# A change to a kernel

A Trainium2 kernel in raw Bass. Each change is traced through the code before it is run; then its result is given, and at the end why.

## The inputs

From the reference program:

~~~python
kernel_name = 'mk_flamingo_gated_d2_seqx_r4_02be8a'
~~~

The reference program's inputs, by name, type and shape:

~~~text
x: float32 [4, 512, 256]
ctx_1024: float32 [4, 64, 256]
g_xattn: float32 [2]
g_ffn: float32 [2]
L0_xattn_Wq: float32 [256, 256]
L0_xattn_Wk: float32 [256, 256]
L0_xattn_Wv: float32 [256, 256]
L0_xattn_Wo: float32 [256, 256]
L0_ffn_gate_w: float32 [8, 256]
L0_ffn_W1: float32 [8, 256, 1024]
L0_ffn_b1: float32 [8, 1024]
L0_ffn_W2: float32 [8, 1024, 256]
L0_ffn_b2: float32 [8, 256]
L0_ffn_sW1: float32 [256, 1024]
L0_ffn_sb1: float32 [1024]
L0_ffn_sW2: float32 [1024, 256]
L0_ffn_sb2: float32 [256]
L1_xattn_Wq: float32 [256, 256]
L1_xattn_bq: float32 [256]
L1_xattn_Wk: float32 [256, 256]
L1_xattn_bk: float32 [256]
L1_xattn_Wv: float32 [256, 256]
L1_xattn_bv: float32 [256]
L1_xattn_ln_gamma: float32 [256]
L1_xattn_ln_beta: float32 [256]
L1_ffn_Wr: float32 [256, 8]
L1_ffn_W1: float32 [8, 256, 1024]
L1_ffn_b1: float32 [8, 1024]
L1_ffn_W2: float32 [8, 1024, 256]
L1_ffn_b2: float32 [8, 256]
~~~

## The kernel

This version passes the check below. Parts that the changes do not touch are left out, as marked.

~~~python
from contextlib import ExitStack
import numpy as np
import concourse.bass as bass
from concourse import mybir
F32 = mybir.dt.float32
F16 = mybir.dt.float16
BF16 = mybir.dt.bfloat16
I32 = mybir.dt.int32
U8 = mybir.dt.uint8
ACT = mybir.ActivationFunctionType
ALU = mybir.AluOpType
AX = mybir.AxisListType.X
P = 128
B, S, D = 4, 512, 256
SC, H, DH = 64, 16, 16
E, F = 8, 1024
T = B * S
TT = T // P
TB = S // P
DC = D // P
FC = F // P
HP = H // 2
SHARED = E
ROUTED = (2 * T + E * (P - 1)) // P
W_SCALE = 64.0
ROW = 2 * D + 6
M_W2, M_DW, M_E1 = range(3)
EPS = 1e-5
SLOT = 4 * 2048
SRING = 4
RAW = 2
RAW1 = RAW + 4
def constants():
# ... lines 34 to 48 left out
    at, where = 0, {}
# ... lines 50 to 53 left out
CONST, WHERE = constants()
# ... lines 55 to 61 left out
def build(nc, a, const, out):
    with ExitStack() as ctx:
        def sb(name, shape, dt):
            return ctx.enter_context(nc.sbuf_tensor(name, shape, dt))
        def sem(name):
            return ctx.enter_context(nc.semaphore(name))
# ... lines 68 to 73 left out
        weights = sb("weights", [P, E + 1, SLOT], F16)
# ... lines 75 to 79 left out
        def cst(name):
            at, n = WHERE[name]
            return const_early[:, at:at + n] if at < EARLY else const_sb[:, at - EARLY:at - EARLY + n]
        ident = cst("ident")
# ... lines 84 to 88 left out
        gate_cols = sb("gate_cols", [P, 2, DC, E], F32)
# ... lines 90 to 127 left out
        work = sb("work", [P, 4096], F32)
        xln = work[:, 0:2048].rearrange("p (k t d) -> p k t d", k=2, t=TB)
        xlnT = work[:, 2048:4096].rearrange("p (k c s) -> p k c s", k=2, c=DC)
# ... lines 131 to 134 left out
        s_hid = work[:, 1024:2048].rearrange("p (k s) -> p k s", k=2)
        s_pair = work[:, 2048:4096].bitcast(F16).rearrange("p (k l s) -> p k l s", k=SRING, l=2)
        row_arena = sb("row_arena", [P, TT * ROW // 2], F32)
        rows_out = row_arena[:, :].bitcast(F16).rearrange("p (t r) -> p t r", t=TT)
        row_words = row_arena[:, :].bitcast(I32).rearrange("p (t r) -> p t r", t=TT)
        rows_meta = row_arena[:, :].rearrange("p (t r) -> p t r", t=TT)[:, :, D:D + 3]
        ctx_in = row_arena[:, 0:512].rearrange("p (t d) -> p t d", t=2)
        ctxT2 = row_arena[:, 1024:2048].rearrange("p (c b m) -> p c b m", c=DC, b=B)
        k_pair = row_arena[:, 2088:3112].bitcast(F16).rearrange("p (l c b m) -> p l c b m", l=2, c=DC, b=B)
        v_pair = row_arena[:, 3112:4136].bitcast(F16).rearrange("p (l b d) -> p l b d", l=2, b=B)
        x_pair = work[:, :].bitcast(F16).rearrange("p (b l c s) -> p b l c s", b=B, l=2, c=DC)
        att = weights[:, 6:8, :].rearrange("p e w -> p (e w)").bitcast(F32)
        prob_pair = att[:, 0:4096].bitcast(F16).rearrange("p (h l s) -> p h l s", h=HP, l=2)
        xln0 = work[:, 2048:4096].rearrange("p (k t d) -> p k t d", k=2, t=TB)
# ... lines 149 to 152 left out
        o_pair = [att[:, at:at + 1024].bitcast(F16).rearrange("p (l c s) -> p l c s", l=2, c=DC) for at in (7168, 5120)]
        pre = weights[:, 4:6, :].rearrange("p e w -> p (e w)").bitcast(F32)
# ... lines 155 to 163 left out
        few = weights[0:2 * E + 1 + E + DC, 3, :].bitcast(F32)[:, 0:F]
        FEW_B1, FEW_GATE, FEW_BQ = (0, E + 1), 2 * E + 1, 3 * E + 1
        few_count = [FEW_BQ + DC] + [FEW_BQ] * (DC - 1) + [FEW_GATE] * (FC - DC)
        kvm_out = att[:, 0:2048]
        kvb_out = att[:, 2048:3072]
        scratch = [weights[:, e, :].bitcast(F32) for e in (E - 1, SHARED)]
# ... lines 170 to 184 stand in the diff
        def turn_ps(s):
            return s_ps if s == 0 else tp_ps
        def normed(s):
            return xln0[:, s, :, :] if s < 2 else xln[:, s % 2, :, :]
        y_ps = bank[6:8]
        s_h_ps, s_y_ps = bank[0:2], bank[2:6]
# ... lines 191 to 197 stand in the diff
        g_ready = sem("g_ready")
        var_ready, rstd_ready = sem("var_ready"), sem("rstd_ready")
        dve_step = sem("dve_step")
        pe_setup, dve_setup, act_setup = sem("pe_setup"), sem("dve_setup"), sem("act_setup")
        kv_stored = sem("kv_stored")
        ln_done, tp_done, xlnT_ready, xlnT_used = sem("ln_done"), sem("tp_done"), sem("xlnT_ready"), sem("xlnT_used")
        x_hi, x_pair_ready = sem("x_hi"), sem("x_pair_ready")
        q_done, q_hi, q_ready = sem("q_done"), sem("q_hi"), sem("q_ready")
        score_done, prob_done, prob_hi = sem("score_done"), sem("prob_done"), sem("prob_hi")
        prob_lo = [sem(f"prob_lo{k}") for k in range(2)]
        o_done, o_hi, o_ready = sem("o_done"), sem("o_hi"), sem("o_ready")
        attended, beta_ready, beta_added = sem("attended"), sem("beta_ready"), sem("beta_added")
        proj_done, x_updated = sem("proj_done"), sem("x_updated")
# ... lines 211 to 216 stand in the diff
        rows_hi, rows_lo = sem("rows_hi"), sem("rows_lo")
        x_stored = [[sem(f"x_stored{n}_{b}") for b in range(B)] for n in range(2)]
        s_turned, s_xT_ready, s_up_done, s_gelu_done = sem("s_turned"), sem("s_xT_ready"), sem("s_up_done"), sem("s_gelu_done")
        s_hi_done, s_down_done = sem("s_hi_done"), sem("s_down_done")
        s_lo_done = sem("s_lo_done")
        s_biased, s_added = sem("s_biased"), sem("s_added")
        words_ready, hot_ready, table_done = (sem(n) for n in ("words_ready", "hot_ready", "table_done"))
        rows_stored = [sem(f"rows_stored{n}") for n in range(2)]
        b2_in = [sem(f"b2_in{n}") for n in range(2)]
        x_back = [sem(f"x_back{b}") for b in range(B)]
        out_stored = sem("out_stored")
        def per_layer(name):
            return [sem(f"{name}_{n}") for n in range(2)]
# ... lines 230 to 238 left out
        unit_count = [2 * 2 * (E + 1), 2 * 2 * E]
        def unit(n, u):
            e, m, half = u // 4, (u // 2) % 2, u % 2
            if n == 0:
                e = (SHARED, *range(E))[e]
            return e, m, half
        def split_to(n, u, low):
            e, m, half = unit(n, u)
            if m == 0:
                at = 2048 * low + 1024 * half
                return weights[:, e, at:at + 1024].rearrange("p (g d) -> p g d", d=D)
            at = 4096 + 2048 * half
            return weights[:, e, at:at + 2048].rearrange("p (f l d) -> p f l d", f=FC // 2, l=2)[:, :, low, :]
        def unit_no(n, u):
# ... lines 253 to 276 stand in the diff
            eng.wait_ge(split_lo[0], len(halves) - pools)
            if pools:
                eng.wait_ge(split_lo[1], pools)
        class BlockAddress:
            def __init__(self, name, at, count, stationary):
                self.reg = nc.tensor.alloc_register(name)
                self.start = weights_at + (2 * (count - 1) if stationary else 0)
                self.at, self.count = 2 * at, count
            def point(self, expert_at):
                nc.tensor.reg_alu(self.reg, expert_at, self.start + self.at, ALU.add)
            def block(self, count=None):
                value = bass.RuntimeValue.of_register_unchecked(
                    self.reg, min_val=self.start + self.at, max_val=self.start + self.at + 2 * SLOT * (E - 1),
                    guaranteed_mod_val=0, out_of_modulus=2)
                return weight_bytes[:, bass.ds(value - self.start, 2 * (count or self.count))].bitcast(F16)
        def tile_loop(eng, n, body):
            assert ROUTED % 2 == 1
# ... lines 294 to 305 left out
            return nc.s_assert_within(e, 0, E - 1, skip_runtime_bounds_check_because="route() clamps the experts to 0 .. E - 1")
        ATTENTION_SPLITS = 4 * 4
        def attention_splits(b, h):
# ... lines 309 to 315 stand in the diff
            return [ATTENTION_SPLITS + i for i, m in enumerate(shared_split_blocks) if first <= m < end]
        def attend0_src(w):
            return a[("L0_xattn_Wq", "L0_xattn_Wk", "L0_xattn_Wv", "L0_xattn_Wo", "L1_xattn_Wq", "L1_xattn_Wk",
                      "L1_xattn_Wv")[w]]
        x_rows = a["x"].rearrange("b s d -> (b s) d")
        def batch_of(rows, b):
            return rows[b * S:(b + 1) * S, :].rearrange("(t p) d -> p t d", p=P)
        @block.sync
        def _(sp):
# ... lines 325 to 338 left out
            sp.dma_start(gate_cols[:, 1, :, :], a["L1_ffn_Wr"].rearrange("(c p) e -> p c e", p=P)).then_inc(in_few, 16)
# ... lines 340 to 348 left out
                load_w(w, in_w1)
            def load_unit(n, u):
                if n == 0 and 4 <= u < AHEAD:
# ... lines 352 to 363 stand in the diff
                else:
                    src = a[f"L{n}_ffn_W{m + 1}"][e, :, :]
                if m == 0:
                    sp.dma_start(raw_at(n, u).rearrange("p g d -> p (g d)"), src[half * P:half * P + P, :]).then_inc(in_raw[raw_no(n, u)], 16)
                else:
                    sp.dma_start(raw_at(n, u), src[half * F // 2:(half + 1) * F // 2, :].rearrange("(f p) d -> p f d", p=P))\
                      .then_inc(in_raw[raw_no(n, u)], 16)
# ... lines 371 to 375 left out
            for u in range(AHEAD + RAW):
                load_unit(0, u)
# ... lines 378 to 382 left out
            for u in range(AHEAD + RAW, 26):
                load_unit(0, u)
            def store_rows(n):
                sp.wait_ge(words_ready, n + 1)
                sp.wait_ge(rows_lo, B * (n + 1))
                sp.dma_start(token_rows[n].rearrange("(t p) r -> p t r", p=P), row_words).then_inc(rows_stored[n], 16)
            def store_x(n, b, ready, count):
                sp.wait_ge(ready, count)
# ... lines 391 to 393 left out
                    sp.wait_ge(x_stored[n][b], 16)
                sp.dma_start(b2_rows[:, :, :], a[f"L{n}_ffn_b2"].partition_broadcast(P)).then_inc(b2_in[n], 16)
            def load_ahead():
# ... lines 397 to 402 stand in the diff
                sp.dma_start(gamma, a["L1_xattn_ln_gamma"].partition_broadcast(P)).then_inc(late_in, 16)
                sp.dma_start(beta, a["L1_xattn_ln_beta"].partition_broadcast(P)).then_inc(late_in, 16)
                sp.dma_start(ones_row, const[0:1, LATE:LATE + P]).then_inc(late_in, 16)
                for u in range(RAW1):
                    sp.wait_ge(rowT_done[0], 6 + 2 * u)
                    load_unit(1, u)
            store_rows(0)
            for u in range(26, 28):
                load_unit(0, u)
# ... lines 412 to 414 left out
            for u in range(28, unit_count[0]):
                load_unit(0, u)
            for b in range(2, B):
                store_x(0, b, s_added, TB * (b + 1))
            biases(0)
            load_ahead()
# ... lines 421 to 432 stand in the diff
            sp.wait_ge(out_stored, 16)
        @block.gpsimd
        def _(pool):
# ... lines 436 to 440 left out
            def reciprocal_roots(first, count):
                for i in range(first, first + count):
                    pool.wait_ge(var_ready, i + 1)
                    nc.gpsimd.tensor_tensor(ln_rstd[:, i % 2, :], ln_rstd[:, i % 2, :], minus_half[:, :], ALU.pow).then_inc(rstd_ready, 1)
            def rows(s):
                b = s % B
# ... lines 447 to 452 stand in the diff
            def gather(n, j, k):
                if at_least(j, 2):
                    pool.wait_ge(rowT_done[n], j - 1)
# ... lines 456 to 468 left out
            def ffn_rows(n):
                def add(j, k):
# ... lines 471 to 476 left out
                    nc.gpsimd.indirect_dma_start(
                        out=x_sum[n], out_offset=bass.IndirectOffsetOnAxis(ap=add_now[:, k:k + 1], axis=0),
                        in_=y_sb[:, k, :], in_offset=None, compute_op=ALU.add).then_inc(added[n], 16)
                def body(j, q, k, last):
# ... lines 481 to 486 left out
                    if at_least(j, 2):
                        add(j - 2, k)
                tile_loop(pool, n, body)
                for j in (ROUTED - 2, ROUTED - 1):
                    add(j, j % 2)
                pool.wait_ge(row_in[1][n], 16 * ((ROUTED + 1) // 2))
            def split(n, u):
                pool.wait_ge(scaled, sum(by_pool(n, v) for v in range(u + 1)))
                nc.gpsimd.tensor_tensor(split_to(n, u, 1), raw_at(n, u), split_to(n, u, 0), ALU.subtract).then_inc(split_lo[1], 1)
            def probs_low(n):
                pool.wait_ge(prob_hi, n + 1)
                h = n % HP
                nc.gpsimd.tensor_tensor(prob_pair[:, h, 1, :], probs[:, n % 2, :], prob_pair[:, h, 0, :], ALU.subtract).then_inc(prob_lo[1], 1)
            reciprocal_roots(0, 2)
            for b in range(B):
                reciprocal_roots(b + 2, 1)
                for h in range(1, HP, 2):
                    probs_low(HP * b + h)
                if b >= 2:
                    rows(b + 2)
            reciprocal_roots(6, 2)
            rows(6)
            rows(7)
            for m in range(B * FC):
                shared_low(m)
                if m == 26:
                    first_rows(0)
            ffn_rows(0)
# ... lines 515 to 535 stand in the diff
        def _(pe):
            expert_at = [pe.alloc_register(f"expert_at{k}") for k in range(2)]
            w1_at = [[[BlockAddress(f"w1_at{f}_{c}_{l}", 2048 * l + 1024 * c + P * f, P, True) for l in range(2)]
                      for c in range(DC)] for f in range(FC)]
            w2_at = [BlockAddress(f"w2_at{f}", 4096 + 2 * D * f, 2 * D, False) for f in range(FC)]
            pe.wait_ge(in_const, 32)
            pe.wait_ge(in_ctx, 16)
            for c in range(DC):
                for t in range(2):
                    m = nc.tensor.transpose(bank[6][:, c * D + t * P:c * D + t * P + P], ctx_in[:, t, c * P:c * P + P], ident)
            m.then_inc(pe_setup, 1)
            def weight_turned(i, w):
                for c in range(DC):
                    for o in range(DC):
                        m = nc.tensor.transpose(bank[i][:, c * D + o * P:c * D + o * P + P], w_in[:, w, o, c * P:c * P + P], ident)
# ... lines 551 to 555 left out
            def transposed(s):
                pe.wait_ge(ln_done, s + 1)
                if 2 <= s <= 4:
                    pe.wait_ge(x_pair_ready, s)
                elif s > 4:
                    pe.wait_ge(xlnT_ready, s - 4)
                for c in range(DC):
                    for t in range(TB):
                        m = nc.tensor.transpose(turn_ps(s)[c][:, t * P:t * P + P], normed(s)[:, t, c * P:c * P + P], ident)
                m.then_inc(tp_done, 1)
# ... lines 566 to 591 left out
            def project(b):
                pe.wait_ge(o_ready, DC * (b + 1))
                for t in range(TB):
                    n = TB * b + t
                    if n >= 2:
                        pe.wait_ge(x_updated, n - 1)
# ... lines 598 to 600 left out
                    m.then_inc(proj_done, 1)
# ... lines 602 to 646 left out
            def logits(n, s):
                pe.wait_ge(xlnT_ready, s - 3)
# ... lines 649 to 652 left out
                m.then_inc(xlnT_used, 1)
            def router_logits(n, between):
                pe.wait_ge(x_updated, TT * (n + 1))
                for b in range(B):
                    s = 8 * n + 4 + b
                    logits(n, s)
                    if b < B - 1:
                        transposed(s + 1)
                    between(b)
            def second_keys(step):
# ... lines 663 to 676 left out
                elif step == 2:
                    pe.wait_ge(dve_setup, 7)
                    for b in range(B):
                        for c in range(DC):
                            for e in range(DC):
                                at = c * D + e * P
                                m = nc.tensor.matmul(bank[2 + b][:, at:at + P], w_in[:, 4, e, c * P:c * P + P], kv_block[:, b, e, :], start=True, stop=True)
                    m.then_inc(pe_setup, 1)
                else:
                    pe.wait_ge(act_setup, 5)
                    for b in range(B):
                        for e in range(DC):
                            at = b % 2 * D + e * P
# ... lines 690 to 715 left out
            def shared_up(m):
# ... lines 717 to 722 left out
                for c in range(DC):
                    hi, lo = s_xT[:, c, :], s_xT[:, DC + c, :]
# ... lines 725 to 729 left out
            def shared_down(m):
                b, f = m // FC, m % FC
                pe.wait_ge(s_lo_done, m + 1)
                at = 4096 + 2 * D * f
                for t in range(TB):
                    if f == 0 and b:
                        pe.wait_ge(s_added, TB * (b - 1) + t + 1)
                    hi, lo = (s_pair[:, m % SRING, l, t * P:t * P + P] for l in range(2))
# ... lines 738 to 743 left out
                i.then_inc(s_down_done, 1)
            def shared_expert():
                pe.wait_ge(rows_lo, B)
# ... lines 747 to 766 left out
            def ffn(n):
# ... lines 768 to 776 left out
                def up(j, q, k):
                    pe.wait_ge(xT_ready[n], j + 1)
                    for half in range(2):
                        if at_least(j, 2):
                            pe.wait_ge(gelu_done[half][n], j - 1)
                        for g in range(FC // 2):
                            f = half * FC // 2 + g
                            o = h_ps[k][half][:, g * P:g * P + P]
                            for c in range(DC):
                                hi, lo = xT[:, k, c * P:c * P + P], xT[:, k, (DC + c) * P:(DC + c) * P + P]
# ... lines 787 to 790 left out
                def down(j, k, after_block):
                    if at_least(j, 2):
                        pe.wait_ge(y_read[n], j - 1)
                    for f in range(FC):
                        if f % (FC // 2) == 0:
                            pe.wait_ge(hid_ready[f // (FC // 2)][n], j + 1)
                        hi, lo = hid_hi[:, k, f * P:f * P + P], hid_lo[:, k, f * P:f * P + P]
# ... lines 798 to 809 left out
                w1_blocks = [w1_at[f][c][l] for f in range(FC) for c in range(DC) for l in range(2)]
                def body(j, q, k, last):
# ... lines 812 to 814 left out
                    def after_block(f):
# ... lines 816 to 818 left out
                        if f and before_end(j, 1):
                            for i in range(len(w1_blocks) * (f - 1) // (FC - 1), len(w1_blocks) * f // (FC - 1)):
# ... lines 821 to 823 left out
                    else:
                        for f in range(FC):
# ... lines 826 to 830 left out
                split_done(pe, n, unit_count[n] - 1)
# ... lines 832 to 839 left out
            pe.wait_ge(act_setup, 4)
            router_logits(0, second_keys)
            shared_expert()
# ... lines 843 to 865 stand in the diff
        @block.scalar
        def _(act):
            act.wait_ge(in_bias, 64)
            nc.scalar.activation(gates[:, 0:4], gates[:, 0:4], ACT.Tanh).then_inc(g_ready, 1)
            act.wait_ge(pe_setup, 2)
            for i in range(2):
                m = nc.scalar.activation(wT[:, i, :, :].rearrange("p c o -> p (c o)"), bank[1 + i][:, :], ACT.Copy)
            m.then_inc(act_setup, 1)
            for pair, i in ((wq_pair, 0), (wo_pair, 3)):
                m = nc.scalar.activation(pair[:, 0, :, :].rearrange("p c o -> p (c o)"), bank[i][:, :], ACT.Copy, scale=W_SCALE)
# ... lines 876 to 881 stand in the diff
                    nc.scalar.activation(raw_at(n, u), raw_at(n, u), ACT.Copy, scale=W_SCALE).then_inc(scaled, 1)
            def read_out(s):
                act.wait_ge(tp_done, s + 1)
                nc.scalar.activation(xlnT[:, s % 2, 0, :], tp_ps[0][:, :], ACT.Copy)
                nc.scalar.activation(xlnT[:, s % 2, 1, :], tp_ps[1][:, :], ACT.Copy).then_inc(xlnT_ready, 1)
            def rows(s):
                b = s % B
                act.wait_ge(ln_done, s + 1)
                if s >= 8:
                    act.wait_ge(x_updated, 2 * TT)
                nc.scalar.activation(rows_out[:, TB * b:TB * b + TB, 0:D], xln[:, s % 2, :, :], ACT.Copy).then_inc(rows_hi, 1)
            def turn_logits(n, b, rows_too):
                s = 8 * n + 4 + b
                if b > 1:
                    act.wait_ge(xlnT_used, 4 * n + b - 1)
                if b or n == 0:
                    read_out(s)
                if rows_too:
                    rows(s)
            def x_high(s):
                act.wait_ge(tp_done, s + 1)
                for c in range(DC):
                    nc.scalar.activation(x_pair[:, s, 0, c, :], turn_ps(s)[c][:, :], ACT.Copy).then_inc(x_hi, 1)
            def q_high(b):
                act.wait_ge(q_done, b + 1)
                for c in range(DC):
                    nc.scalar.activation(q_pair[:, 0, c, :], q_ps[c][:, :], ACT.Copy, scale=1.0 / W_SCALE).then_inc(q_hi, 1)
            def o_high(b, c):
                act.wait_ge(o_done, DC * b + c + 1)
                if b >= 2:
                    act.wait_ge(proj_done, TB * (b - 1))
                nc.scalar.activation(o_pair[b % 2][:, 0, c, :], o_ps[c][:, :], ACT.Copy).then_inc(o_hi, 1)
            def few_columns():
# ... lines 915 to 918 left out
                nc.scalar.activation(gate_cols[:, 0, :, :], few_ps[:, 0:DC, FEW_GATE:FEW_GATE + E], ACT.Copy).then_inc(act_setup, 1)
# ... lines 920 to 965 left out
            def shared_expert():
                for m in range(B * FC):
                    b, f = m // FC, m % FC
                    if f == 0:
                        for half in range(2):
                            act.wait_ge(s_turned, 2 * b + half + 1)
                            if half == 0 and b:
                                act.wait_ge(s_up_done, FC * b)
                            nc.scalar.activation(s_xT[:, :, half * 2 * P:(half + 1) * 2 * P], s_xT_ps, ACT.Copy).then_inc(s_xT_ready, 1)
# ... lines 975 to 980 left out
                    if m >= SRING:
                        act.wait_ge(s_down_done, m - SRING + 1)
                    nc.scalar.activation(s_pair[:, m % SRING, 0, :], s_hid[:, m % 2, :], ACT.Copy).then_inc(s_hi_done, 1)
                    if m == 2:
                        weights_of_experts(0)
                    for u in shared_splits(m, m + 1):
# ... lines 987 to 990 left out
                        split(0, u)
            def ffn(n):
                act.wait_ge(routed, n + 1)
                def body(j, q, k, last):
                    e = expert_of(act, j)
                    for half in range(2):
# ... lines 997 to 999 left out
                        for g in range(FC // 2):
                            f = half * FC // 2 + g
# ... lines 1002 to 1004 left out
                tile_loop(act, n, body)
            shared_expert()
            ffn(0)
# ... lines 1008 to 1021 stand in the diff
            V = nc.vector
            chain, norms = [0], [0]
            def link(ins):
# ... lines 1025 to 1030 left out
            V.tensor_copy(ident16[:, :], ident).then_inc(pad_ready, 1)
            link(V.tensor_copy(before16[:, :], cst("before")))
            dve.wait_ge(pe_setup, 1)
            ctx_ps = bank[6][:, :].rearrange("p (c s) -> p c s", c=DC)
# ... lines 1035 to 1039 left out
            def weight_pairs():
                dve.wait_ge(act_setup, 2)
                for pair, i in ((wq_pair, 0), (wo_pair, 3)):
                    m = V.scalar_tensor_tensor(pair[:, 1, :, :].rearrange("p c o -> p (c o)"), bank[i][:, :], W_SCALE,
                                               pair[:, 0, :, :].rearrange("p c o -> p (c o)"), ALU.mult, ALU.subtract)
                m.then_inc(dve_setup, 1)
            def keys():
                dve.wait_ge(pe_setup, 3)
                kT = bank[2][:, :].rearrange("p (c b s) -> p c b s", c=DC, b=B)
# ... lines 1049 to 1052 left out
                for c in range(DC):
                    for j in range(2):
                        m = V.scalar_tensor_tensor(k_pair[:, 1, c, :, SC * j:SC * j + SC], kT[:, c, :, :], cst("kmask")[:, j:j + 1],
                                                   k_pair[:, 0, c, :, SC * j:SC * j + SC], ALU.mult, ALU.subtract)
                m.then_inc(dve_setup, 1)
            def head_values():
# ... lines 1059 to 1063 left out
                V.tensor_tensor(v_pair[:, 1, :, :], v_heads[:, :, :], v_pair[:, 0, :, :], ALU.subtract).then_inc(dve_setup, 1)
            def second_keys(step):
# ... lines 1066 to 1072 left out
                elif step == 1:
                    dve.wait_ge(pe_setup, 8)
                    for b in range(B):
                        for c in range(DC):
                            at = (b // 2 * DC + c) * P
# ... lines 1078 to 1083 left out
            def split(n, u):
                dve.wait_ge(split_hi, unit_no(n, u) + 1)
                V.scalar_tensor_tensor(split_to(n, u, 1), raw_at(n, u), W_SCALE, split_to(n, u, 0), ALU.mult, ALU.subtract).then_inc(split_lo[0], 1)
            def moments(src):
                k = norms[0] % 2
                norms[0] += 1
                for t in range(TB):
                    m = V.bn_stats(ln_stats[:, t, :], src[:, t, :])
                link(m)
                for t in range(TB):
                    m = V.bn_aggr(ln_mv[:, k, t, :], ln_stats[:, t, :])
                link(m)
                V.tensor_scalar(ln_rstd[:, k, :], ln_mv[:, k, :, 1], EPS, None, ALU.add).then_inc(var_ready, 1)
                return norms[0]
            def normalise(src, dst, number):
                k = (number - 1) % 2
                dve.wait_ge(rstd_ready, number)
                for t in range(TB):
                    m = V.tensor_scalar(dst[:, t, :], src[:, t, :], ln_mv[:, k, t, 0:1], ln_rstd[:, k, t:t + 1], ALU.subtract, ALU.mult)
                return m
            def batch(b):
                return x_sb[:, TB * b:TB * b + TB, :]
            def norm_begin(s):
                if s < B:
                    dve.wait_ge(in_x[s], 16)
                return moments(batch(s % B))
            def norm_end(s, number):
                if s in (2, 3):
                    dve.wait_ge(q_done, s - 1)
                elif s >= 4:
                    dve.wait_ge(tp_done, s - 1)
                if s % 8 >= 6:
                    dve.wait_ge(rows_lo, s // 8 * B + s % 8 - 5)
                normalise(batch(s % B), normed(s), number).then_inc(ln_done, 1)
# ... lines 1118 to 1124 left out
            def add_attention0(b):
                for t in range(TB):
                    n = TB * b + t
                    dve.wait_ge(proj_done, n + 1)
                    V.scalar_tensor_tensor(x_sb[:, n, :], p_ps[n % 2][:, 0:D], gates[:, 5:6], x_sb[:, n, :], ALU.mult, ALU.add).then_inc(x_updated, 1)
                dve.wait_ge(x_updated, TB * b + TB)
# ... lines 1131 to 1135 left out
            def o_low(b, c):
                dve.wait_ge(o_hi, DC * b + c + 1)
                V.tensor_tensor(o_pair[b % 2][:, 1, c, :], o_ps[c][:, :], o_pair[b % 2][:, 0, c, :], ALU.subtract).then_inc(o_ready, 1)
            def attention0(b):
                number = norm_begin(b + 2)
                for h in range(0, HP, 2):
                    n = HP * b + h
                    dve.wait_ge(prob_hi, n + 1)
                    V.tensor_tensor(prob_pair[:, h, 1, :], probs[:, n % 2, :], prob_pair[:, h, 0, :], ALU.subtract).then_inc(prob_lo[0], 1)
# ... lines 1145 to 1166 left out
            def pick_experts(n):
                dve.wait_ge(xlnT_used, 4 * (n + 1))
                V.tensor_copy(lg[:, :, :].rearrange("p t e -> p (t e)"), p_ps[0][:, 0:TT * E]).then_inc(logits_done, 1)
# ... lines 1170 to 1179 left out
                V.tensor_tensor(picked16[:, 0:TT, :], pick[0][:, :, :], pick[1][:, :, :], ALU.add).then_inc(picked_ready, 1)
                V.tensor_tensor(top[0][:, :], top[0][:, :], top[1][:, :], ALU.subtract).then_inc(diff_ready, 1)
# ... lines 1182 to 1229 left out
            def row_words_of(n):
                dve.wait_ge(sig_ready, n + 1)
                dve.wait_ge(rows_hi, B * (n + 1))
# ... lines 1233 to 1237 left out
                V.tensor_scalar(rows_meta[:, :, M_E1], order[0][:, :], -1.0, float(E), ALU.mult, ALU.add).then_inc(words_ready, 1)
            def shared_result(b):
# ... lines 1240 to 1242 left out
                V.tensor_tensor(batch(b), batch(b), sb2_row.unsqueeze(1).broadcast_to([P, TB, D]), ALU.add).then_inc(s_biased, 1)
                dve.wait_ge(s_biased, (TB + 1) * b + 1)
                dve.wait_ge(s_down_done, FC * (b + 1))
                for t in range(TB):
                    x_tile = x_sb[:, TB * b + t, :]
                    V.scalar_tensor_tensor(x_tile, s_y_ps[t][:, 0:D], gates[:, 4:5], x_tile, ALU.mult, ALU.add).then_inc(s_biased, 1)
                for t in range(TB):
                    x_tile = x_sb[:, TB * b + t, :]
                    dve.wait_ge(s_biased, (TB + 1) * b + 2 + t)
                    V.scalar_tensor_tensor(x_tile, s_y_ps[t][:, D:2 * D], gates[:, 4:5], x_tile, ALU.mult, ALU.add).then_inc(s_added, 1)
            def ffn(n):
# ... lines 1254 to 1258 left out
                def pick_weight(j, k):
# ... lines 1260 to 1263 left out
                    V.tensor_tensor(row_weight[:, bass.ds(j, 1)], pick_w[:, k:k + 1], words[:, M_W2:M_W2 + 1], ALU.add).then_inc(weight_picked[n], 1)
                def split_hidden(j, k):
                    if at_least(j, 2):
                        dve.wait_ge(down_done[n], j - 1)
                    for half in range(2):
# ... lines 1269 to 1272 left out
                        V.tensor_tensor(hid_lo[:, k, f], hid[:, k, f], hid_hi[:, k, f], ALU.subtract).then_inc(hid_ready[half][n], 1)
                def result(j, q, k):
# ... lines 1275 to 1280 left out
                    V.scalar_tensor_tensor(y_sb[:, k, :], y_ps[k][:, 0:D], 1.0 / W_SCALE, b2_rows[:, bass.ds(e, 1), :].rearrange("p a d -> p (a d)"),
                                           ALU.mult, ALU.add).then_inc(biased[n], 1)
                    dve.wait_ge(biased[n], j + 1)
                    V.scalar_tensor_tensor(y_sb[:, k, :], y_ps[k][:, D:2 * D], 1.0 / W_SCALE, y_sb[:, k, :], ALU.mult, ALU.add).then_inc(y_read[n], 1)
# ... lines 1285 to 1301 left out
            first = norm_begin(0)
# ... lines 1303 to 1316 left out
            third = norm_begin(6)
            add_attention0(B - 1)
            last = norm_begin(7)
            norm_end(6, third)
            second_keys(0)
            norm_end(7, last)
# ... lines 1323 to 1326 left out
            for u in shared_splits(0, FC):
                split(0, u)
            shared_result(0)
            place_rows(0)
            for u in shared_splits(FC, 2 * FC):
                split(0, u)
            shared_result(1)
            row_tokens(0)
            for u in shared_splits(2 * FC, 3 * FC):
                split(0, u)
            shared_result(2)
            for u in shared_splits(3 * FC, 4 * FC):
                split(0, u)
# ... lines 1340 to 1343 left out
            V.tensor_scalar(beta, beta, gates[:, 1:2], None, ALU.mult).then_inc(beta_ready, 1)
            def sums1(b):
                u = normed(8 + b)
# ... lines 1347 to 1354 stand in the diff
                u = normed(8 + b)
                link(normalise(u, u, number))
                link(V.tensor_tensor(u, u, gamma.unsqueeze(1).broadcast_to([P, TB, D]), ALU.mult))
                dve.wait_ge(beta_added, b + 1)
                V.tensor_tensor(batch(b), batch(b), u, ALU.add).then_inc(x_updated, TB)
                dve.wait_ge(x_updated, TT + TB * (b + 1))
            def second_norm(b):
                dve.wait_ge(x_back[b], 16)
                layer_norm(8 + b)
            for u in range(RAW1):
# ... lines 1365 to 1383 stand in the diff
            row_tokens(1)
            ffn(1)
def kernel(**inputs):
# ... lines 1387 to 1399 left out
~~~

## The check

Each version is built for the chip and then run in the instruction-level simulator with its race detector on. The run must end, and the outputs must be finite and agree with the reference within bounds. A version can fail by a data race, a semaphore race, a deadlock, NaN or inf, wrong values, a read of memory that it has not written, or a refusal by the build. The simulator fills memory that was never written with NaN and refuses most reads of bytes that still belong to an earlier tile.

## Change 1, to the kernel above

~~~diff
--- before.py
+++ after.py
@@ -170,15 +170,20 @@
         from_tile = [w[:, 0:TT * (ROUTED + 2)].rearrange("p (t i) -> p t i", t=TT) for w in scratch]
         tile_hot = [w[:, 704:704 + TT * (ROUTED + 1)].bitcast(F16).rearrange("p (k t i) -> p k t i", k=2, t=TT) for w in scratch]
         row_hot = [w[:, 1408:1408 + TT * P].bitcast(F16).rearrange("p (k t r) -> p k t r", k=2, t=TT) for w in scratch]
-        late = row_arena[:, :]
+        late = weights[:, SHARED, :].bitcast(F32)
         kvm = late[:, 0:2048].rearrange("p (b c e) -> p b c e", b=B, c=DC)
         kvb = late[:, 2048:3072].rearrange("p (b d) -> p b d", b=B)
         gamma = late[:, 3072:3328]
         beta = late[:, 3328:3584]
         ones_row = late[0:1, 3584:3584 + P]
+        last_place = weights[:, E - 1, :].bitcast(F32)
+        router_xln = last_place[:, 0:2048].rearrange("p (k t d) -> p k t d", k=2, t=TB)
+        router_xlnT = last_place[:, 2048:4096].rearrange("p (k c s) -> p k c s", k=2, c=DC)
         bank = [ctx.enter_context(nc.psum_tensor(f"bank{i}", [P, 512], F32)) for i in range(8)]
         tp_ps, q_ps, o_ps, s_ps, p_ps = bank[0:2], bank[0:2], bank[2:4], bank[4:6], bank[6:8]
         kv_ps = bank[2:4]
+        def attended_ps(i):
+            return bank[2 + 2 * (i // TB % 2) + i % TB // 2][:, i % 2 * D:i % 2 * D + D]
         few_ps = bank[7][:, 0:FC * 32].rearrange("p (f r) -> p f r", f=FC)
         xT_ps = [bank[k][:, 0:256].bitcast(F16) for k in range(2)]
         h_ps = [bank[2:4], bank[4:6]]
@@ -191,7 +196,7 @@
         s_xT_ps = bank[6][:, :].bitcast(F16).rearrange("p (c r) -> p c r", c=2 * DC)
         in_const, in_ctx, in_w, in_w1, in_few, in_bias, in_sb2 = (sem(n) for n in ("in_const", "in_ctx", "in_w", "in_w1", "in_few", "in_bias", "in_sb2"))
         in_x = [sem(f"in_x{b}") for b in range(B)]
-        in_raw = [sem(f"in_raw{k}") for k in range(RAW + 12)]
+        in_raw = [sem(f"in_raw{k}") for k in range(RAW + 8 + 16)]
         padded = sem("padded")
         pad_ready = sem("pad_ready")
         consts_ready = sem("consts_ready")
@@ -211,6 +216,7 @@
         split_hi, scaled = sem("split_hi"), sem("scaled")
         split_lo = [sem(f"split_lo{k}") for k in range(2)]
         late_in = sem("late_in")
+        router_ln_done, router_tp_done, router_xlnT_ready = sem("router_ln_done"), sem("router_tp_done"), sem("router_xlnT_ready")
         logits_done = sem("logits_done")
         diff_ready, sig_ready = sem("diff_ready"), sem("sig_ready")
         picked_ready, count_done, routed = sem("picked_ready"), sem("count_done"), sem("routed")
@@ -253,24 +259,38 @@
             return u + (unit_count[0] if n else 0)
         AHEAD = 8
         PLACE = 12
+        LAST_SPLITS = 24
+        ROWS_AT, LATE6_AT, LATE5_AT, WORK_AT = (RAW + 4 * i for i in range(4))
+        PLACES1 = [*range(RAW), *range(ROWS_AT, ROWS_AT + 4), *range(LATE6_AT, LATE6_AT + 4), *range(LATE5_AT, LATE5_AT + 4),
+                   *range(RAW), *range(LATE6_AT, LATE6_AT + 4), *range(RAW), *range(LATE6_AT, LATE6_AT + 4),
+                   *range(WORK_AT, WORK_AT + 4), *range(RAW)]
+        assert len(PLACES1) == unit_count[1]
         def raw_no(n, u):
             if n == 0:
                 return RAW + u if u < AHEAD else u % RAW
-            k = u % RAW1
+            k = PLACES1[u]
             return k if k < RAW else AHEAD + k
         def raw_at(n, u):
             k = raw_no(n, u)
             if k < RAW:
                 return raw[:, k, :].rearrange("p (g d) -> p g d", d=D)
-            e, at = (PLACE // 4 - 1 + (k - RAW) // 4, (k - RAW) % 4) if n == 0 else (SHARED, k - RAW - AHEAD)
-            return weights[:, e, :].bitcast(F32)[:, 1024 * at:1024 * (at + 1)].rearrange("p (g d) -> p g d", d=D)
+            if n == 0:
+                at = k - RAW
+                area = weights[:, PLACE // 4 - 1 + at // 4, :].bitcast(F32)
+            else:
+                at = PLACES1[u] - RAW
+                area = (row_arena, weights[:, 6, :].bitcast(F32), weights[:, 5, :].bitcast(F32), work)[at // 4]
+            return area[:, 1024 * (at % 4):1024 * (at % 4 + 1)].rearrange("p (g d) -> p g d", d=D)
+        def last_user(u):
+            before = [v for v in range(u) if PLACES1[v] == PLACES1[u]]
+            return before[-1] if before else None
         def raw_loaded(n, u):
             if n == 0:
                 return 16 if u < AHEAD else 16 * ((u - AHEAD) // RAW + 1)
             before = (unit_count[0] - AHEAD) // RAW if raw_no(1, u) < RAW else 0
-            return 16 * (before + u // RAW1 + 1)
+            return 16 * (before + PLACES1[:u + 1].count(PLACES1[u]))
         def by_pool(n, u):
-            return n == 1 and u >= RAW1 and u % 2 == 1
+            return n == 1 and (u >= RAW1 and u % 2 == 1 or u >= LAST_SPLITS)
         def split_done(eng, n, u):
             halves = [(m, v) for m in range(n + 1) for v in range(unit_count[m]) if m < n or v <= u]
             pools = sum(by_pool(m, v) for m, v in halves)
@@ -309,7 +329,7 @@
             n = HP * b + h
             return range(ATTENTION_SPLITS * n // (B * HP), ATTENTION_SPLITS * (n + 1) // (B * HP))
         def attention1_splits(b):
-            first, count = RAW1, unit_count[1] - RAW1
+            first, count = RAW1, LAST_SPLITS - RAW1
             return range(first + count * b // B, first + count * (b + 1) // B)
         shared_split_blocks = [*range(0, 10), *range(19, 29)]
         def shared_splits(first, end):
@@ -352,12 +372,13 @@
                     sp.wait_ge(pe_setup, 4)
                 if n == 0 and u >= AHEAD + RAW:
                     split_done(sp, 0, u - RAW)
-                if n == 1 and u < RAW:
-                    split_done(sp, 0, unit_count[0] - 1)
-                elif n == 1 and u < RAW1:
-                    sp.wait_ge(s_down_done, B * FC)
-                elif n == 1:
-                    split_done(sp, 1, u - RAW1)
+                if n == 1:
+                    if u < RAW:
+                        split_done(sp, 0, unit_count[0] - 1)
+                    elif last_user(u) is not None:
+                        split_done(sp, 1, last_user(u))
+                    elif PLACES1[u] >= WORK_AT:
+                        sp.wait_ge(x_updated, 2 * TT)
                 e, m, half = unit(n, u)
                 if e == SHARED:
                     src = (a["L0_ffn_sW1"], a["L0_ffn_sW2"])[m]
@@ -397,6 +418,7 @@
                 sp.wait_ge(s_turned, 2 * B)
                 sp.wait_ge(rows_stored[0], 16)
                 sp.wait_ge(kv_stored, 32)
+                sp.wait_ge(s_down_done, B * FC)
                 sp.wait_ge(rowT_done[0], 4)
                 sp.dma_start(kvm.rearrange("p b c e -> p (b c e)"), kv_dram).then_inc(late_in, 16)
                 sp.dma_start(kvb.rearrange("p b d -> p (b d)"), kv_bias_dram).then_inc(late_in, 16)
@@ -421,12 +443,14 @@
             sp.wait_ge(added[0], 16 * ROUTED)
             for b in range(B):
                 sp.dma_start(x_sb[:, TB * b:TB * b + TB, :], batch_of(x_sum[0], b)).then_inc(x_back[b], 16)
-            for u in range(RAW1, unit_count[1]):
+            for u in range(RAW1, 26):
                 load_unit(1, u)
             for b in range(B):
                 store_x(1, b, x_updated, TT + TB * (b + 1))
+            for u in range(26, unit_count[1]):
+                load_unit(1, u)
             store_rows(1)
-            sp.wait_ge(ln_done, 16)
+            sp.wait_ge(router_ln_done, B)
             biases(1)
             sp.wait_ge(added[1], 16 * ROUTED)
             sp.dma_start(out.rearrange("b s d -> (b s) d"), x_sum[1][0:T, :]).then_inc(out_stored, 16)
@@ -447,6 +471,10 @@
                 pool.wait_ge(rows_hi, s // 8 * B + b + 1)
                 hi = rows_out[:, TB * b:TB * b + TB, 0:D]
                 nc.gpsimd.tensor_tensor(rows_out[:, TB * b:TB * b + TB, D:2 * D], xln[:, s % 2, :, :], hi, ALU.subtract).then_inc(rows_lo, 1)
+            def router_rows_low(b):
+                pool.wait_ge(rows_hi, B + b + 1)
+                hi = rows_out[:, TB * b:TB * b + TB, 0:D]
+                nc.gpsimd.tensor_tensor(rows_out[:, TB * b:TB * b + TB, D:2 * D], router_xln[:, b % 2, :, :], hi, ALU.subtract).then_inc(rows_lo, 1)
             def shared_low(m):
                 pool.wait_ge(s_hi_done, m + 1)
                 nc.gpsimd.tensor_tensor(s_pair[:, m % SRING, 1, :], s_hid[:, m % 2, :], s_pair[:, m % SRING, 0, :], ALU.subtract).then_inc(s_lo_done, 1)
@@ -515,21 +543,25 @@
             pool.wait_ge(beta_ready, 1)
             roots = 2 * B
             reciprocal_roots(roots, 2)
-            for b in range(B):
+            roots += 2
+            def add_beta(b):
                 pool.wait_ge(ln_done, 9 + b)
                 nc.gpsimd.tensor_tensor(x_sb[:, TB * b:TB * b + TB, :], x_sb[:, TB * b:TB * b + TB, :],
                                         beta.unsqueeze(1).broadcast_to([P, TB, D]), ALU.add).then_inc(beta_added, 1)
-                reciprocal_roots(roots + 2 + 2 * b if b < 2 else roots + 4 + b, 1)
+            add_beta(0)
+            add_beta(1)
+            for b in range(B):
                 for u in attention1_splits(b):
                     if by_pool(1, u):
                         split(1, u)
-                if b < 2:
-                    reciprocal_roots(roots + 3 + 2 * b, 1)
-            reciprocal_roots(4 * B, 2)
-            for s in range(12, 16):
-                rows(s)
-                if s < 14:
-                    reciprocal_roots(s + 6, 1)
+                norms = 3 if b < B - 2 else 2
+                reciprocal_roots(roots, norms)
+                roots += norms
+                if b < B - 2:
+                    add_beta(b + 2)
+                router_rows_low(b)
+            for u in range(LAST_SPLITS, unit_count[1]):
+                split(1, u)
             first_rows(1)
             ffn_rows(1)
         @block.tensor
@@ -843,23 +875,44 @@
             ffn(0)
             pe.wait_ge(late_in, 80)
             pe.wait_ge(y_read[0], ROUTED)
-            transposed(8)
-            for b in range(B):
+            def attention1(b):
                 s = 8 + b
-                if b < B - 1:
-                    transposed(s + 1)
                 pe.wait_ge(xlnT_ready, s - 3)
+                if b >= 2:
+                    pe.wait_ge(attended, TB * (b - 1))
                 for t in range(TB):
                     i = TB * b + t
-                    if i >= 2:
-                        pe.wait_ge(attended, i - 1)
-                    o = p_ps[i % 2][:, 0:D]
-                    nc.tensor.matmul(o, ones_row, kvb[0:1, b, :], start=True, stop=False)
+                    nc.tensor.matmul(attended_ps(i), ones_row, kvb[0:1, b, :], start=True, stop=False)
                     for c in range(DC):
-                        m = nc.tensor.matmul(o, xlnT[:, s % 2, c, t * P:t * P + P], kvm[:, b, c, :], start=False, stop=c == DC - 1)
+                        m = nc.tensor.matmul(attended_ps(i), xlnT[:, s % 2, c, t * P:t * P + P], kvm[:, b, c, :], start=False, stop=c == DC - 1)
                     m.then_inc(proj_done, 1)
-            transposed(12)
-            router_logits(1, lambda b: None)
+            def router1(b, after):
+                pe.wait_ge(router_ln_done, b + 1)
+                pe.wait_ge(xlnT_ready, after - 3)
+                if b:
+                    pe.wait_ge(router_xlnT_ready, b)
+                for c in range(DC):
+                    for t in range(TB):
+                        m = nc.tensor.transpose(tp_ps[c][:, t * P:t * P + P], router_xln[:, b % 2, t, c * P:c * P + P], ident)
+                m.then_inc(router_tp_done, 1)
+                pe.wait_ge(router_xlnT_ready, b + 1)
+                for t in range(TB):
+                    i = TB * b + t
+                    for c in range(DC):
+                        m = nc.tensor.matmul(p_ps[0][:, i * E:i * E + E], router_xlnT[:, b % 2, c, t * P:t * P + P], gate_cols[:, 1, c, :], start=c == 0, stop=c == DC - 1)
+                m.then_inc(xlnT_used, 1)
+            transposed(8)
+            transposed(9)
+            attention1(0)
+            attention1(1)
+            for b in range(B):
+                if b < B - 2:
+                    if b:
+                        pe.wait_ge(router_xlnT_ready, b)
+                    transposed(10 + b)
+                router1(b, min(10 + b, 8 + B - 1))
+                if b < B - 2:
+                    attention1(b + 2)
             router_counts(1)
             row_table(1)
             ffn(1)
@@ -876,6 +929,13 @@
             m.then_inc(act_setup, 1)
             def split(n, u):
                 act.wait_ge(in_raw[raw_no(n, u)], raw_loaded(n, u))
+                if n == 1 and u % 4 == 0 and u >= 4 * 5:
+                    split_done(act, 1, u - 1 if u > 4 * 5 else LATE5_AT + 3)
+                    if u == 4 * (E - 1):
+                        act.wait_ge(xlnT_used, 2 * B)
+                        act.wait_ge(rows_lo, 2 * B)
+                if n == 1 and u == 4 * 6 + 2:
+                    split_done(act, 1, u - 1)
                 nc.scalar.activation(split_to(n, u, 0), raw_at(n, u), ACT.Copy, scale=W_SCALE).then_inc(split_hi, 1)
                 if by_pool(n, u):
                     act.wait_ge(split_hi, unit_no(n, u) + 1)
@@ -1008,14 +1068,26 @@
             act.wait_ge(down_done[0], ROUTED)
             for u in range(RAW1):
                 split(1, u)
+            def router_read_out(b):
+                act.wait_ge(router_tp_done, b + 1)
+                nc.scalar.activation(router_xlnT[:, b % 2, 0, :], tp_ps[0][:, :], ACT.Copy)
+                nc.scalar.activation(router_xlnT[:, b % 2, 1, :], tp_ps[1][:, :], ACT.Copy).then_inc(router_xlnT_ready, 1)
+                if b == 0:
+                    split_done(act, 1, RAW1 - 1)
+                nc.scalar.activation(rows_out[:, TB * b:TB * b + TB, 0:D], router_xln[:, b % 2, :, :], ACT.Copy).then_inc(rows_hi, 1)
+            read_out(8)
+            read_out(9)
             for b in range(B):
-                read_out(8 + b)
                 for u in attention1_splits(b):
                     split(1, u)
-            read_out(8 + B)
-            for b in range(B):
-                turn_logits(1, b, True)
+                if b < B - 2:
+                    read_out(10 + b)
+                router_read_out(b)
+            for u in range(LAST_SPLITS, LAST_SPLITS + 2):
+                split(1, u)
             weights_of_experts(1)
+            for u in range(LAST_SPLITS + 2, unit_count[1]):
+                split(1, u)
             ffn(1)
         @block.vector
         def _(dve):
@@ -1347,8 +1419,9 @@
                 dve.wait_ge(tp_done, 9 + b)
                 for t in range(TB):
                     i = TB * b + t
-                    dve.wait_ge(proj_done, TT + i + 1)
-                    V.tensor_tensor(u[:, t, :], p_ps[i % 2][:, 0:D], u[:, t, :], ALU.add).then_inc(attended, 1)
+                    if t % 2 == 0:
+                        dve.wait_ge(proj_done, TT + i + 2)
+                    V.tensor_tensor(u[:, t, :], attended_ps(i), u[:, t, :], ALU.add).then_inc(attended, 1)
                 dve.wait_ge(attended, TB * (b + 1))
                 return moments(u)
             def add_attention1(b, number):
@@ -1365,19 +1438,25 @@
                 split(1, u)
             second_norm(0)
             second_norm(1)
+            def router_norm_end(b, number):
+                if b >= 2:
+                    dve.wait_ge(router_tp_done, b - 1)
+                    dve.wait_ge(rows_lo, B + b - 1)
+                normalise(batch(b), router_xln[:, b % 2, :, :], number).then_inc(router_ln_done, 1)
             for b in range(B):
+                splits = [u for u in attention1_splits(b) if not by_pool(1, u)]
+                for u in splits[:-1]:
+                    split(1, u)
                 number = sums1(b)
-                for u in attention1_splits(b):
-                    if not by_pool(1, u):
-                        split(1, u)
+                split(1, splits[-1])
                 add_attention1(b, number)
-                if b < 2:
-                    second_norm(b + 2)
-            numbers = [norm_begin(12), norm_begin(13)]
-            for s in range(12, 16):
-                norm_end(s, numbers[s - 12])
-                if s < 14:
-                    numbers.append(norm_begin(s + 2))
+                if b < B - 2:
+                    dve.wait_ge(x_back[b + 2], 16)
+                    later = norm_begin(10 + b)
+                number = moments(batch(b))
+                if b < B - 2:
+                    norm_end(10 + b, later)
+                router_norm_end(b, number)
             pick_experts(1)
             row_words_of(1)
             place_rows(1)
~~~

### Trace

1. Hunks in order.
 - Views: `late` moves to `weights[:, SHARED]`; `router_xln` and `router_xlnT` are placed in `weights[:, E - 1]`; `attended_ps` uses banks 2 to 5.
 - Semaphores: `in_raw` grows from 14 to 26, and three `router_*` semaphores are added.
 - Units: `PLACES1`, `raw_no`, `raw_at`, `raw_loaded`, `by_pool`. `attention1_splits` stops at 24.
 - sync: waits per place, `s_down_done` moved, loads 26 to 31 after the stores, `router_ln_done` before `biases(1)`.
 - gpsimd: new order of roots, `add_beta`, `router_rows_low`, splits 24 to 31.
 - tensor: `attention1`, `router1`. scalar: extra split waits, `router_read_out`. vector: `router_norm_end`, interleaved norms.

2. Place table. The lengths 2+4+4+4+2+4+2+4+4+2 sum to 32 = `unit_count[1]`. Places run 0 to 17, so `raw_no` gives at most 8+17 = 25, inside 26 semaphores. `raw_at` indexes `at` 0 to 15 over four areas; the last word is 4096, and `row_arena` has 16*518/2 = 4144. `raw_loaded`: places 0 and 1 had (36-8)/2 = 14 earlier loads; the others are fresh semaphores 10 to 25. Each reload waits on its previous user, so no count mixes two loads in flight.

3. Do loads overwrite raw data still being read? u=14 waits for splits through 0, u=16 through 6, u=20 through 14, u=22 through 16, u=25 through 19, u=30 through 20. Units 6 to 13 have no wait of their own, but sync has already waited for `added[0]` at `16 * ROUTED`, which follows every layer-0 matmul on weights 5 and 6. Units 2 to 5 land in `row_arena`, after `rows_stored[0]`. Closed.

4. Do splits write over raw places? Expert 5 (u=20) overwrites units 10 to 13; `split_done(act, 1, LATE5_AT + 3)` is index 13. Expert 6: raw 22 holds f16 0-2047, 23 holds 2048-4095, 24 holds 4096-6143, 25 holds 6144-8191. u=24 and 25 write 0-4095, after `split_done` through 23; u=26 and 27 write 4096-8191, after `split_done(act, 1, u - 1)` = 25. Expert 7 (u=28) waits for `xlnT_used` 8 and `rows_lo` 8, the last PE and gpsimd reads of the router buffers; the scalar reads are earlier on its own queue and followed by `rows_lo`. Every gpsimd low half follows `scaled`, after these waits.

5. Work as raw place. Units 26 to 29 wait for `x_updated` 32. The last increment is batch 3's add, which reads `u`; it follows attention matmul 15, so `xlnT` is finished with, and `tp_done` 12, so `xln` is too. If `hid` shares work (its line is left out), the first up matmul of `ffn(1)` still comes after `split_done(pe, n, unit_count[n] - 1)`.

6. `late` in SHARED. Sync waits for `s_down_done` B*FC before the five loads, so the shared expert's reads are over. Could layer-1 routing tables in `scratch` overwrite live `kvm`, `gamma` or `beta`? `pick_experts(1)` first waits for `xlnT_used` 8, behind all attention matmuls on PE; `gamma` is read earlier on Vector, and gpsimd's `beta` reads end before `beta_added` 4, already waited for. The table writers themselves are left out; the printed order places them after this wait.

7. PSUM. Batch 0 uses banks 2 and 3, batch 1 uses 4 and 5, batch 2 uses 2 and 3 again after `attended` 4, batch 3 after 8. Each bank holds two accumulation groups run one after the other: the Trainium skill's PSUM page says `first_mm` clears bits and not data over the bank, so the finished first half survives. Vector reads a bank only after `proj_done` `TT + i + 2` at even t, so both its groups are complete and no collision arises. The h banks are free after `y_read[0]` ROUTED. Router logits write bank 6, read after `xlnT_used` 8.

8. Banks 0 and 1 alternate between `transposed` and `router1`. `transposed(10)` waits `xlnT_ready` 6 (read_out 9), `router1(0, 10)` waits 7 (read_out 10), `transposed(11)` waits `router_xlnT_ready` 1, `router1(1, 11)` waits `xlnT_ready` 8, and b=2 and 3 wait for router copies 2 and 3. `xlnT` slot 0 is rewritten by read_out(10) after `tp_done` 11, issued after `attention1(1)`; the TensorE page says matmuls complete in program order. The same order protects `router_xlnT` slot 0 at b=2.

9. Norm numbers. Layer 0 ends at 8; second_norm gives 9 and 10. Vector b=0: sums 11, batch 2's norm 12, router 13; b=1: 14, 15, 16; b=2: 17, 18; b=3: 19, 20. Gpsimd: roots(8,2), (10,3), (13,3), (16,2), (18,2), all 20. Slots: 11 is in k=0 and consumed before 13; 12 is in k=1 and consumed before 14; 15 is consumed before 17. No slot is lost.

10. Deadlock at b=0? Vector needs root 11 and `beta_added` 1, both earlier on gpsimd than anything needing batch 0's router. Root 13 needs `x_updated`, already produced. `add_beta(2)` waits `ln_done` 11, which needs only roots 11 to 13 and `tp_done` 9. `router_rows_low(0)` waits `rows_hi` 5 from scalar, which needs `router_tp_done` 1, available from `router_norm_end(0)` and read_out(10). No cycle.

11. Deadlock later? At b=1 scalar splits 10 to 14 precede read_out(11); Vector splits 10, 12 and 14 need only `split_hi`. At b=2 `router_norm_end` needs `rows_lo` 5, done in gpsimd's b=0. At b=3 splits 19 to 23 need loads waiting on splits at most 17. Scalar does 24 and 25, then expert weights, which Vector reaches without splits above 23. Loads 26 to 31 need `x_updated` 32 and splits 20 and 21. `store_rows(1)` follows on sync, and gpsimd's splits 24 to 31 do not wait on it. Progress holds.

12. Rows. Scalar writes `rows_out` of layer 1 after `split_done(act, 1, RAW1 - 1)`, covering units 2 to 5 in `row_arena`. `router_xln` slot reuse at b=2 waits `router_tp_done` 1 and `rows_lo` 5, the latter following scalar's copy. `biases(1)` waits `router_ln_done` 4, the last read of `x_sb` by Vector, replacing `ln_done` 16, which would now never arrive.

13. Gather destinations: could the gathers of `first_rows(1)` land in work while gpsimd still reads units 26 to 29? Their definition is left out, but `first_rows(0)` is issued at m=26 of the shared expert, while work holds its `s_hid` and `s_pair`; so work from word 1024 up is not a destination there.

14. Weighing: no fault follows from printed lines. The riskiest new access is raw data inside weights 6 while expert 6 is split into it, closed by `split_done(act, 1, u - 1)` at 24 and 26. Hidden overlays of work and scratch leave some doubt. The forecast is a pass.

Verdict before the run: it passes the check (chance of passing: 80 in 100).

### Result

The version passed the check.

## Why change 1 passed

A near version failed with a data race:

~~~text
PsumBankConflict: PSUM bank conflict (core 0): DVE READ(bank2) and the earlier PE WRITE(bank2) both use PSUM bank 2, partitions 0-31, and nothing orders them: the earlier instruction is PE instruction #3755 and engine DVE is only synchronized with PE instructions through #3752.
Prior Instruction I-2676 :  PE Matmult out=[dt.float32@bank2_set+256:[[512, 128], [1, 256]]] in=[dt.float32@weights_set+33024:[[36864, 128], [1, 256]], dt.float32@work_set+2688:[[4096, 128], [1, 128]]] start_tensor_calc=False stop_tensor_calc=True tile_size=(128, 128) tile_position=(0, 0)  update:S[proj_done]++1
[cut]
~~~

From that version to this one:

~~~diff
--- before.py
+++ after.py
@@ -1420,5 +1420,6 @@
                 for t in range(TB):
                     i = TB * b + t
-                    dve.wait_ge(proj_done, TT + i + 1)
+                    if t % 2 == 0:
+                        dve.wait_ge(proj_done, TT + i + 2)
                     V.tensor_tensor(u[:, t, :], attended_ps(i), u[:, t, :], ALU.add).then_inc(attended, 1)
                 dve.wait_ge(attended, TB * (b + 1))
~~~

The version holds because Vector never reads a bank that PE may still be writing. `attended_ps` packs two tiles into one bank: for batch 0, tiles 0 and 1 share bank 2, in columns 0 to 255 and 256 to 511. PE moves on from tile 0 to tile 1 without waiting for Vector.

The near version waited `proj_done` at `TT + i + 1`, which is 17 for tile 0. That covers only tile 0's last matmul. The message fits: the PE write is at `bank2_set+256`. Its operands `weights_set+33024` and `work_set+2688` are `kvm` at b=0, c=1 and `xlnT` at c=1, t=1. So it is tile 1's last matmul, #3755, three matmuls after #3752, where Vector's synchronisation stops.

The passing line waits `TT + i + 2` at even t: 18 before tiles 0 and 1, 20 before tiles 2 and 3, and 32 for the last pair. `proj_done` ends at 32. In the other direction, PE waits `attended` at `TB * (b - 1)` before it reuses a bank.

The rule is that two engines must not use one bank and quadrant at the same time, even at disjoint columns. The message applies it, and the Trainium skill's PSUM page gives it for the chip.

The trace in hindsight. The forecast was right. Step 7 decided it: it found the pairing of groups per bank and the `TT + i + 2` wait, exactly what the near version lacked.

One false step, 10: `ln_done` 11 "needs only roots 11 to 13 and `tp_done` 9". `norm_end(10, later)` uses number 12, so root 13 is not needed; it also needs `x_back[2]`, `beta_added` 1 and `proj_done` 20 through earlier Vector work. No cycle results.

Step 13 infers from left-out gather lines and does not cover words 0 to 1023. Step 5 on `hid`, steps 6 and 11 on the table writers and expert weights, and step 12 on `biases` also lean on left-out lines. The pass settles those doubts for the simulator.

To carry over. When a change packs two matmul groups into one PSUM bank, check that the reader's wait covers the last write to that bank, not just to its own columns, and that PE waits for the reads before it reuses the bank.
